# A change to a kernel

A Trainium2 kernel in raw Bass. Each change is traced through the code before it is run; then its result is given, and at the end why.

## The inputs

The reference program's inputs, by name, type and shape:

~~~text
x: float32 [32, 128, 144]
cond_1152: float32 [32, 144]
L0_cond_W_qkv: float32 [144, 432]
L0_cond_b_qkv: float32 [432]
L0_cond_W_proj: float32 [144, 144]
L0_cond_b_proj: float32 [144]
L0_cond_W_fc1: float32 [144, 576]
L0_cond_b_fc1: float32 [576]
L0_cond_W_fc2: float32 [576, 144]
L0_cond_b_fc2: float32 [144]
L0_cond_W_ada: float32 [144, 864]
L0_cond_b_ada: float32 [864]
L1_cond_w_adaln: float32 [144, 864]
L1_cond_b_adaln: float32 [864]
L1_cond_w_qkv: float32 [144, 432]
L1_cond_b_qkv: float32 [432]
L1_cond_w_proj: float32 [144, 144]
L1_cond_b_proj: float32 [144]
L1_cond_w_gate: float32 [144, 4]
L1_cond_w1: float32 [4, 144, 576]
L1_cond_b1: float32 [4, 576]
L1_cond_w2: float32 [4, 576, 144]
L1_cond_b2: float32 [4, 144]
L2_cond_ln1_w: float32 [144]
L2_cond_ln1_b: float32 [144]
L2_cond_wq: float32 [144, 144]
L2_cond_wk: float32 [144, 144]
L2_cond_wv: float32 [144, 144]
L2_cond_wo: float32 [144, 144]
L2_cond_wo_b: float32 [144]
L2_cond_ln2_w: float32 [144]
L2_cond_ln2_b: float32 [144]
L2_cond_fc1_w: float32 [144, 576]
L2_cond_fc1_b: float32 [576]
L2_cond_fc2_w: float32 [576, 144]
L2_cond_fc2_b: float32 [144]
L2_cond_ada_w: float32 [144, 864]
L2_cond_ada_b: float32 [864]
L3_cond_P: float32 [144, 64]
L3_cond_W: float32 [2016, 144]
L3_cond_b: float32 [2016]
~~~

## The kernel

This version passes the check below. Parts that the changes do not touch are left out, as marked.

~~~python
import numpy as np
import concourse.bass as bass
from concourse import mybir
from contextlib import ExitStack
F32 = mybir.dt.float32
F32R = mybir.dt.float32r
ALU = mybir.AluOpType
ACT = mybir.ActivationFunctionType
AX = mybir.AxisListType
NB, T, C = 32, 128, 144
NH, HD = 16, 9
LAYERS = 3
C0 = 128
C1 = C - C0 + 1
S3 = 3 * C1
XW = C0 + S3
G, HG, HP = 4, 4, 32
WQKV = 2 * G * 128 + C
WC = 3 * C
FF = 4 * C
NE = 4
EXPERTS = (1, NE, 1)
FTILES = ((5,), (5, 4, 5, 4), (5,))
FTOT = tuple(sum(f) for f in FTILES)
WM = (FF, NE * FF + NE, FF)
WMX = max(WM)
# ... lines 27 to 29 left out
MT = 4
NM = NB // MT
NP = NB // 2
NL = NP + MT // 2
RD = 64
# ... lines 35 to 38 left out
K_ID, K_MQ, K_MK, K_MH, K_MW, K_IOTA, K_EYE, K_SGN, K_LOW = 0, 128, 129, 130, 131, 132, 133, 197, 261
K_N = K_LOW + NE * NE
FWD, BWD = 15, 6
RADD = bass.bass_isa.ReduceOp.add
def wait(eng, sem, value):
    if isinstance(value, int) and value <= 0:
        return
    eng.wait_ge(sem, value)
def cut(start, size):
    return slice(start, start + size) if isinstance(start, int) else bass.ds(start, size)
def program(nc, d, out, gates_dram, skew_dram):
    ctx = ExitStack()
    with ctx:
        def sb(name, shape, dt=F32):
            return ctx.enter_context(nc.sbuf_tensor(name, shape, dt))
        def sem(name):
            return ctx.enter_context(nc.semaphore(name))
        X = sb("X", [128, NB * C])
        K = sb("K", [128, K_N])
        ident = K[:, K_ID:K_ID + 128]
# ... lines 59 to 68 left out
        Ahi, Alo = sb("Ahi", [C0, WC], F32R), sb("Alo", [C0, WC], F32R)
        AW3 = sb("AW3", [128, WC], F32R)
        Mhi, Mlo = sb("Mhi", [C0, WMX], F32R), sb("Mlo", [C0, WMX], F32R)
        MW3 = sb("MW3", [128, WMX], F32R)
        wp0, wp1 = sb("wp0", [C0, 2, C]), sb("wp1", [128, 2, C])
        A4 = sb("A4", [128, NHALF * RD])[:, :]
# ... lines 75 to 91 stand in the diff
        BIG = sb("BIG", [128, 10240 + 2 * WMX])
        VAf = sb("VA", [128, 4 * NH * HP + 32])
        VA = VAf[:, 0:4 * NH * HP].rearrange("p (b h w) -> p b h w", b=4, h=NH)
        def V_heads(slot):
            half = 8 * HP + HD + 1
            return VAf[:, slot * NH * HP:slot * NH * HP + 2 * half].rearrange("p (j n) -> p j n", j=2)[:, :, 0:8 * HP]\
                .rearrange("p j (h w) -> p j h w", w=HP)[:, :, :, 0:HD]
# ... lines 99 to 101 left out
        oT = BIG[:, 5410:5922].rearrange("p (b n) -> p b n", b=2)
# ... lines 103 to 124 left out
        qprod, qtau, qdiag = sb("qprod", [128, 2, C]), sb("qtau", [128, RD]), sb("qdiag", [128, RD])
        qs, qc = sb("qscalars", [128, 8]), sb("qexponents", [128, 2])
# ... lines 127 to 133 stand in the diff
        SW1 += [BIG[0:C1, 4608:5120], crow[0:C1, :, :].rearrange("p l c -> p (l c)")[:, 0:512],
                gate[0:C1, :, :].rearrange("p b c -> p (b c)")[:, 0:512], b2[0:C1, :, :].rearrange("p e c -> p (e c)")[:, 0:512]]
# ... lines 136 to 143 left out
        PS = [PSA[:, 0:512], PSA[:, 512:1024], PSB[:, 0:512], PSB[:, 512:1024]]
# ... lines 145 to 154 left out
            sem("columns_turned"), sem("columns_ready"))
        s_cln = sem("columns_steps")
# ... lines 157 to 165 stand in the diff
        pv_done, ot_ev = sem("pv_done"), sem("ot_copied")
        otr_done, rs_done, norm_done = sem("o_back"), sem("rsum_done"), sem("o_normalised")
        ot2_done, oT_ev = sem("o_transposed"), sem("oT_copied")
# ... lines 169 to 176 left out
        g_tp, g_row = sem("router_product"), sem("router_rows_ready")
        m_gate = [sem("mlp_gate_loaded0"), sem("mlp_gate_loaded1")]
        q_ld, q_step, qr_done = sem("p_loaded"), sem("qr_step"), sem("u_ready")
        q_ps, q_at, q_row = sem("p_transposed"), sem("p_rows_ready"), [sem("column_broadcast0"), sem("column_broadcast1")]
# ... lines 181 to 187 left out
        def load_rows(eng, dst, rows, s):
            eng.dma_start(dst[0:C1 - 1, :], rows[C0:C, :]).then_inc(s, 16)
            eng.dma_start(dst[C1 - 1:C1, :], rows[C:C + 1, :]).then_inc(s, 16)
# ... lines 191 to 199 left out
        def n_h(l, mlp):
            return l * (NP + NM + 1) + mlp * (NP + 1)
# ... lines 202 to 209 left out
        def qkv_bank(pn, s):
            return PS[3 if pn % NP == 0 and s else 4]
        def turn_bank(pn, j):
            return PS[5 if j == 3 else 4]
        def tail_bank(b):
            return PS[3 if b == NB - 2 else 7]
        def compact(t, rows):
            qk = t[0:rows, 0:2 * G * 128].rearrange("p (h w) -> p h w", w=HP)[:, :, 0:HD]
# ... lines 218 to 223 stand in the diff
            sp.dma_start(ctmp[:, 0, :], d["cond_t"][0:C0, :]).then_inc(ld_cond, 16)
            sp.dma_start(ctmp[0:C - C0, 1, :], d["cond_t"][C0:C, :]).then_inc(ld_cond, 16)
            sp.dma_start(K[:, :], d["consts"]).then_inc(ld_cond, 16)
# ... lines 227 to 237 left out
            def load_wp(l):
                for n in range(NH):
                    h, at = 8 * (n % 2) + 4 * (n // 4 % 2) + 2 * (n // 8) + n // 2 % 2, HD * n
                    rows = max(0, min(HD, C0 - at))
                    if rows:
                        sp.dma_start(wp0[at:at + rows, l % 2, :], d[f"wp{l}"][HD * h:HD * h + rows, :]).then_inc(ld_wp, 16)
                    if rows < HD:
                        at = max(at, C0) - C0
                        sp.dma_start(wp1[at:at + HD - rows, l % 2, :], d[f"wp{l}"][HD * h + rows:HD * h + HD, :]).then_inc(ld_wp, 16)
                sp.dma_start(wp1[C - C0:C1, l % 2, :], d[f"wp{l}"][C:C + 1, :]).then_inc(ld_wp, 16)
# ... lines 248 to 252 left out
            sp.dma_start(lnc[0:S3, 4:8], d["ln_col"][C0:XW, :]).then_inc(ld_ln, 16)
# ... lines 254 to 257 left out
            for l in range(LAYERS):
# ... lines 259 to 261 left out
                wait(sp, f2_done, n_unit(l) * MT)
                nt = EXPERTS[l] * FT
                sp.dma_start(w2[:, 0:nt, :], d[f"w2_{l}"].rearrange("(t p) c -> p t c", p=128)).then_inc(ld_w2, 16)
                if l == 1:
                    sp.dma_start(b2[:, :, :].rearrange("p e c -> p (e c)"),
                                 d["b2_1"].rearrange("o e c -> o (e c)").broadcast_to([128, NE * C])).then_inc(ld_w2, 16)
# ... lines 268 to 271 left out
                def load_mlp_gate(m, par):
                    wait(sp, res_done, n_batch(l, 1) + MT * (m - 1) if m > 1 else n_batch(l, 0))
                    for s in range(MT):
                        sp.dma_start(mgate[:, par, s * C:(s + 1) * C],
                                     gates_dram[cut(MT * m + s, 1), (2 * l + 1) * C:(2 * l + 2) * C]
                                     .broadcast_to([128, C])).then_inc(m_gate[par], 16)
# ... lines 278 to 288 left out
                if l == 1:
                    for s in range(2):
                        sp.dma_start(P0[s * RD:(s + 1) * RD, :].rearrange("i (n j) -> i n j", n=NHALF),
                                     skew_dram[s * NHALF:(s + 1) * NHALF, :].rearrange("n (i j) -> i n j", i=RD)).then_inc(sk_ld, 16)
# ... lines 293 to 313 left out
        def _(dve):
            V = nc.vector
            V.memset(sc1[:, :], 1.0).then_inc(s_silu, 1)
# ... lines 317 to 322 stand in the diff
            dve.wait_ge(s_silu, 2)
            V.reciprocal(ctmp[:, 2, :], ctmp[:, 2, :])
# ... lines 325 to 328 left out
            for q in range(4):
                last = V.memset(onec[q * NB:(q + 1) * NB, :], float(q % 2))
# ... lines 331 to 337 stand in the diff
                dve.wait_ge(va_set, 2)
                for j in range(2):
                    at = j * (HD + 1) + HD
# ... lines 341 to 345 left out
            def columns(l, ps):
                dve.wait_ge(s_ct, 1 if l == 0 else LAYERS)
                V.tensor_copy(col0[:, l, :, :], ps[:, 0:128].rearrange("p (k n) -> p k n", k=4))
                V.tensor_copy(col1[:, l, :, :], ps[0:S3, 128:256].rearrange("p (k n) -> p k n", k=4)).then_inc(s_cev, 1)
# ... lines 350 to 367 left out
            def qkv_split(l):
# ... lines 369 to 371 left out
                hi, lo, w3 = (t[:, 0:2 * C].rearrange("p (h w) -> p h w", w=HD) for t in (Ahi, Alo, AW3))
                V.tensor_tensor(lo, qk, hi.bitcast(F32), ALU.subtract)
                V.tensor_tensor(Alo[:, 2 * C:WC], v, Ahi[:, 2 * C:WC].bitcast(F32), ALU.subtract).then_inc(a_split, 1)
# ... lines 375 to 378 left out
            def mlp_split(l, q):
# ... lines 380 to 383 left out
                V.tensor_tensor(Mlo[:, at], wr[:, at], Mhi[:, at].bitcast(F32), ALU.subtract).then_inc(m_split, 1)
# ... lines 385 to 420 left out
            def normalise(b, slot):
                mu, rs = mean[:, cut(b, 1)], rstd[:, cut(b, 1)]
                V.tensor_scalar(xh[:, slot, 0:C0], xb(b, 0, C0), mu, rs, ALU.subtract, ALU.mult)
# ... lines 424 to 433 stand in the diff
                dve.wait_ge(y_read, ny + 1)
                V.tensor_tensor(xb(b), xb(b), ytmp[:, b % 2, :], ALU.add).then_inc(x_new, 1)
                dve.wait_ge(x_new, n + 1)
                dve.wait_ge(s_const, 1)
                V.bn_stats(st6[:, cut(b, 1), :], xb(b)).then_inc(res_done, 1)
# ... lines 439 to 452 stand in the diff
                                    PSA[:, :].rearrange("p (r g k) -> p r g k", r=2, g=G),
                                    AX.X, ALU.max, negate=True).then_inc(max_done, 1)
                def max_row(b, u):
                    dve.wait_ge(mt_done, NB * l + b + 1)
                    q = Q[:, u // 2, :, (u % 2) * 128:(u % 2) * 128 + 128]
                    V.tensor_tensor(q, q.bitcast(F32), PS[5][:, 0:128].rearrange("p (o n) -> p o n", o=1).broadcast_to([128, G, 128]),
# ... lines 459 to 462 left out
                def inverse_sums(b, u):
                    dve.wait_ge(otr_done, NB * l + b + 1)
                    V.reciprocal(rsum[:, u % 2, :].rearrange("p (s j) -> p s j", j=2), back_heads(b)[:, :, :, HD]).then_inc(rs_done, 1)
# ... lines 466 to 473 left out
                def pair(i, dev=None, stats=None, late=None):
                    def at(lag):
                        return 0 <= i - lag < NB // 2
                    def step(k):
# ... lines 478 to 544 left out
                def passage(rows, low, ones):
# ... lines 546 to 565 left out
                return pair, qk_low, h_second, passage
            def mlp(l, nxt):
                if nxt:
                    next_pair, next_low, next_second, next_passage = nxt
                def mlp_rows(m, par, part=range(MT)):
                    for s in part:
                        normalise(MT * m + s, MT * par + s)
# ... lines 573 to 579 stand in the diff
                        rt[:, 0:16], rt[:, 16:80], rt[:, 80:144], rt[:, 144:160], rt[:, 160:176], rt[:, 176:192],
                        rt[:, 192:208], rt[:, 208:224], rt[:, 224:228], rt[:, 228:232], rt[:, 232:236], rt[:, 236:240],
                        rt[:, 240:256])
                    def q4(a):
                        return a.rearrange("p (s e j) -> p s e j", s=MT, e=NE)
                    lj = lg.rearrange("p (s o j) -> p s o j", s=MT, o=1).broadcast_to([128, MT, NE, NE])
                    le = lg.rearrange("p (s e o) -> p s e o", s=MT, o=1).broadcast_to([128, MT, NE, NE])
                    low = K[:, K_LOW:K_N].rearrange("p (o e j) -> p o e j", o=1, e=NE).broadcast_to([128, MT, NE, NE])
                    if not first:
                        dve.wait_ge(g_th, m + 1)
                        dve.wait_ge(g_steps, n0 + 10)
# ... lines 591 to 593 left out
                        dve.wait_ge(g_steps, n0 + 11)
                        V.tensor_tensor(cw, t0, t1, ALU.add).then_inc(g_steps, 1)
                        dve.wait_ge(g_steps, n0 + 12)
# ... lines 597 to 599 left out
                    dve.wait_ge(g_steps, n0 + 1)
                    V.tensor_tensor(q4(gt), lj, le, ALU.is_gt)
                    V.tensor_tensor(q4(eq), lj, le, ALU.is_equal).then_inc(g_steps, 1)
                    dve.wait_ge(g_steps, n0 + 2)
                    V.tensor_tensor(q4(eq), q4(eq), low, ALU.mult).then_inc(g_steps, 1)
                    dve.wait_ge(g_steps, n0 + 3)
                    V.tensor_tensor(gt, gt, eq, ALU.add).then_inc(g_steps, 1)
                    dve.wait_ge(g_steps, n0 + 4)
                    V.tensor_reduce(rk, gt.rearrange("p (a j) -> p a j", j=NE), AX.X, ALU.add).then_inc(g_steps, 1)
                    dve.wait_ge(g_steps, n0 + 5)
                    V.tensor_scalar(r0, rk, 0.0, 0.5, ALU.is_equal, ALU.mult)
                    V.tensor_scalar(r1, rk, 1.0, 0.5, ALU.is_equal, ALU.mult).then_inc(g_steps, 1)
                    dve.wait_ge(g_steps, n0 + 6)
                    V.tensor_tensor(t0, r0, lg, ALU.mult)
                    V.tensor_tensor(t1, r1, lg, ALU.mult).then_inc(g_steps, 1)
                    dve.wait_ge(g_steps, n0 + 7)
                    V.tensor_reduce(m0, t0.rearrange("p (s e) -> p s e", s=MT), AX.X, ALU.add)
                    V.tensor_reduce(m1, t1.rearrange("p (s e) -> p s e", s=MT), AX.X, ALU.add).then_inc(g_steps, 1)
                    dve.wait_ge(g_steps, n0 + 8)
                    V.tensor_tensor(df, m0, m1, ALU.subtract).then_inc(g_steps, 1)
# ... lines 620 to 673 left out
                def expert_sums(m, e, batches, gate_par=None, gr=None):
# ... lines 675 to 677 left out
                    for s in batches:
                        n = (n_unit(l) + EXPERTS[l] * m + e) * MT + s
                        ps = PS[6 + s % 2][:, 0:C]
# ... lines 681 to 701 left out
                def mlp_out(m, par, gr, part=range(MT)):
                    last_n = (n_unit(l) + EXPERTS[l] * (m + 1)) * MT
                    n0 = n_batch(l, 1) + MT * m
# ... lines 705 to 825 left out
            attentions = [attention(l) for l in range(LAYERS)]
            for l in range(LAYERS):
                pair, passage = attentions[l][0], attentions[l][3]
                rows, low, step, mlp_out = mlp(l, attentions[l + 1] if l + 1 < LAYERS else None)
# ... lines 830 to 860 left out
        def _(act):
            S = nc.scalar
            act.wait_ge(ld_cond, 48)
            S.activation(ctmp[:, 2, :], ctmp[:, 0, :], ACT.Exp, scale=-1.0).then_inc(s_e, 1)
            S.activation(ctmp[0:C - C0, 3, :], ctmp[0:C - C0, 1, :], ACT.Exp, scale=-1.0).then_inc(s_e, 1)
# ... lines 866 to 870 left out
            def column_rows(l, ps):
                act.wait_ge(s_cps, l + 1)
                S.activation(crow[:, l, :], ps[:, 0:XW], ACT.Identity, bias=onec[:, 0:1]).then_inc(s_crow, 1)
            column_rows(0, PS[0])
            act.wait_ge(q_ps, 1)
            S.activation(QA[:, :], PS[6][:, 0:C], ACT.Copy).then_inc(q_at, 1)
# ... lines 877 to 881 left out
            def mlp_cast(l, q):
# ... lines 883 to 887 left out
                S.activation(Mhi[:, at], wr[:, at], ACT.Copy).then_inc(m_cast, 1)
                S.activation(MW3[0:S3, at], wr3[:, at], ACT.Copy).then_inc(m_cast, 1)
            def qkv_cast(l):
                wr, wr3 = raw(WQKV)
                act.wait_ge(ld_wq, 112 * (l + 1))
                wait(act, qkv_ps, NB * l)
                for t, (qk, v) in ((Ahi, compact(wr, C0)), (AW3[0:S3, :], compact(wr3, S3))):
                    S.activation(t[:, 0:2 * C].rearrange("p (h w) -> p h w", w=HD), qk, ACT.Copy)
                    S.activation(t[:, 2 * C:WC], v, ACT.Copy).then_inc(a_cast, 1)
            def setup_rest():
# ... lines 898 to 901 left out
                S.activation(gate_rows, PS[6][:, 0:GT], ACT.Copy).then_inc(s_gev, 1)
            def skew_copies():
                act.wait_ge(sk_ps, 2)
                for h in range(2):
                    S.activation(SV[:, h * 512:(h + 1) * 512], PS[2 + h][:, :], ACT.Copy).then_inc(sk_ev, 1)
# ... lines 907 to 919 stand in the diff
                    act.wait_ge(hf_ready, n_h(l, 0) + P + 1)
                    if P >= 2:
# ... lines 922 to 930 stand in the diff
                    wait(act, qk_turn, 4 * pn - 2 + 2 * s if pn else 0)
                    if n < 2:
# ... lines 933 to 946 stand in the diff
                    wait(act, s2_done, 4 * (pn - 2) + 2 * s + 2)
                    S.activation((Q, KK)[j % 2][:, pn % 2, :, s * 128:(s + 1) * 128],
                                 turn_bank(pn, j)[:, :].rearrange("p (g n) -> p g n", g=G), ACT.Copy).then_inc(qk_rd, 1)
                def exps(b, u, a):
                    act.wait_ge(s2_done, 2 * (NB * l + b) + 2 - a)
                    if b == 0:
                        wait(act, f2_done, n_unit(l) * MT)
                    if l == 1 and b == 0:
                        act.wait_ge(sk_st, 64)
                    wait(act, pv_done, NB * l + b - 1)
                    S.activation(PT[:, u % 2, a, :], PSB[:, :], ACT.Exp, scale=float(HD) ** -0.5).then_inc(exp_done, 1)
                def out_copy(b, u):
                    n = NB * l + b
                    act.wait_ge(pv_done, n + 1)
                    wait(act, otr_done, n - 1)
                    S.activation(OTs[:, u % 2, :], PS[6][:, 0:256], ACT.Copy).then_inc(ot_ev, 1)
                def oT_copy(b, u):
# ... lines 964 to 971 stand in the diff
                    e, o, pn = 2 * i, 2 * i + 1, NP * l + i
# ... lines 973 to 980 stand in the diff
                        oT_copy(e - 4, e % 2)
                    if last:
                        exps(o - 2, o % 2, 1)
                    if at(0):
                        qk_copy(pn, 2)
                    if at(1):
                        out_copy(e - 2, e % 2)
                    if at(0):
# ... lines 989 to 995 stand in the diff
                        oT_copy(o - 4, o % 2)
                    if at(-1):
                        qk_copy(pn + 1, 0)
# ... lines 999 to 1010 left out
                def passage(gelus, modulate, cast):
# ... lines 1012 to 1019 left out
                    gelus(0, 0, 0, range(1, 2))
                    modulate(1, range(2))
                    out_copy(b + 3, 1)
                    oT_copy(b + 2, 0)
                    gelus(0, 0, 0, range(2, 4))
# ... lines 1025 to 1038 stand in the diff
                gelu = ACT.Gelu if l == 2 else ACT.Gelu_apprx_tanh
                def mlp_modulate(m, part=range(MT)):
# ... lines 1041 to 1059 stand in the diff
                def gelus(m, par, e, part=None):
                    j0 = sum(FTILES[l][:e])
                    for j in range(j0, j0 + FTILES[l][e]) if part is None else part:
                        n = n_f1(l) + FTOT[l] * m + j
                        act.wait_ge(f1_done, n + 1)
                        if m:
                            wait(act, f2_done, (n_unit(l) + (4 * (m - 1) + 2 + e // 2 * 2 if l == 1 else m - 1)) * MT)
# ... lines 1067 to 1070 left out
                        S.activation(hm[0:rows, slot, :], PS[(par * FTOT[l] + j) % 2][0:rows, :], gelu).then_inc(gelu_done, 1)
                def mlp_step(m, par):
# ... lines 1073 to 1076 left out
                    act.wait_ge(g_tp, m + 1)
                    S.activation(logits, PS[2][0:NE, :], ACT.Copy).then_inc(g_row, 1)
# ... lines 1079 to 1081 left out
                    S.activation(rt[:, 236:240], rt[:, 232:236], ACT.Tanh).then_inc(g_th, 1)
# ... lines 1083 to 1093 left out
                def x_copy(q):
                    act.wait_ge(t_ps, q + 1)
                    wait(act, z_ps, q - 1)
                    at = (q % 2) * 512
                    S.activation(xT0[:, at:at + 512], PS[2][:, :], ACT.Copy)
                    S.activation(xT1[:, at:at + 512], PS[3][0:C - C0, :], ACT.Copy).then_inc(t_ev, 1)
# ... lines 1100 to 1139 left out
            attentions = [attention(l) for l in range(LAYERS)]
            qkv_cast(0)
            for l in range(LAYERS):
                pair = attentions[l][0]
                gelus, modulate, cast, step = mlp(l, attentions[l + 1] if l + 1 < LAYERS else None)
                if l == 0:
                    pair(-2)
                    pair(-1)
                for i in range(NP):
# ... lines 1149 to 1155 stand in the diff
        def _(pe):
            mm = nc.tensor.matmul
            def column_products(l, ps):
                for src, s, first in ((AC0, sc0, True), (AC1, sc1, False)):
                    for kind in range(4):
                        last = mm(ps[kind * NB:(kind + 1) * NB, 0:XW], s[:, :], src[l][:, kind * XW:(kind + 1) * XW],
                                  start=first, stop=not first)
                last.then_inc(s_cps, 1)
            def columns_turn(l, ps):
                pe.wait_ge(s_crow, l + 1)
                nc.tensor.transpose(ps[:, 0:128], crow[:, l, 0:C0], ident)
                nc.tensor.transpose(ps[0:S3, 128:256], crow[:, l, C0:XW], ident).then_inc(s_ct, 1)
# ... lines 1168 to 1185 left out
            column_products(0, PS[0])
            pe.wait_ge(q_ld, 64)
# ... lines 1188 to 1196 stand in the diff
                        a, b = b, a
                    last = mm(o, a, b, start=(k == 0), stop=(k == 3))
                return last
            def attention(l):
                def turn(P, par):
                    pe.wait_ge(xh_ready, n_batch(l, 0) + 2 * P + (4 if P == NL - 1 else 2))
                    if P < 2:
                        wait(pe, hf_ready, n_h(l, 0) + P)
                    else:
                        pe.wait_ge(mrow, NB * l + 2 * P - 3)
# ... lines 1207 to 1211 left out
                def qkv_product(P, s):
                    pn = NP * l + P
                    pe.wait_ge(h_ready, n_h(l, 0) + P + 1)
                    if P:
                        pe.wait_ge(qk_rd, 4 * pn - 1 + 3 * s)
                    else:
                        wait(pe, qk_rd, 4 * pn)
# ... lines 1219 to 1237 stand in the diff
                        wait(pe, max_done, 2 * (NB * l + b1) + a)
                    if b2 is not None:
                        pe.wait_ge(mrow, NB * l + b2 + 1)
                        wait(pe, exp_done, 2 * (NB * l + b2) + a)
                    for g in range(G):
                        for r in range(2):
                            if b1 is not None:
                                rows, q0, par = slice(HP * (2 * a + r), HP * (2 * a + r + 1)), (b1 % 2) * 128, b1 // 2 % 2
                                one = mm(PS[r][:, g * 128:(g + 1) * 128], Q[rows, par, g, q0:q0 + 128],
                                         KK[rows, par, g, q0:q0 + 128], start=True, stop=True)
                                if g == G - 1 and r == 1:
                                    one.then_inc(s1_done, 1)
# ... lines 1250 to 1256 left out
                def pv(b, u, a):
# ... lines 1258 to 1260 left out
                    if a == 1:
                        wait(pe, ot_ev, n)
                        pe.wait_ge(v_ev, n + 1)
# ... lines 1264 to 1271 left out
                def max_turn(b):
                    pe.wait_ge(max_done, 2 * (NB * l + b + 1))
                    if b % 2 == 0:
                        pe.wait_ge(qk_rd, 4 * (NP * l + b // 2 + 1))
                    else:
                        pe.wait_ge(hf_ready, n_h(l, 0) + b // 2 + 3)
                    nc.tensor.transpose(PS[5][:, 0:128], nmax, ident).then_inc(mt_done, 1)
# ... lines 1279 to 1296 left out
                def pair(i):
                    def at(lag):
                        return 0 <= i - lag < NB // 2
# ... lines 1300 to 1349 left out
                def passage(first, turn_rows):
# ... lines 1351 to 1360 left out
                    pe.wait_ge(h_ready, n_h(l, 0) + NL)
# ... lines 1362 to 1379 left out
            def mlp(l, nxt):
                if nxt:
                    next_pair, next_turn, next_product, next_qk, next_passage = nxt
                def turn_rows(m, par):
                    pe.wait_ge(xh_ready, n_batch(l, 1) + MT * (m + 1))
                    pe.wait_ge(hf_ready, n_h(l, 1) + m)
                    if m == 1:
                        pe.wait_ge(mrow, NB * (l + 1))
                        pe.wait_ge(qk_rd, 4 * NP * (l + 1))
                    for s in range(MT):
                        slot = MT * par + s
                        nc.tensor.transpose(PS[5][:, s * 128:(s + 1) * 128], xh[:, slot, 0:C0], ident)
                        last = nc.tensor.transpose(PS[4][0:S3, s * 128:(s + 1) * 128], xh[:, slot, C0:XW], ident)
                    last.then_inc(xt_done, 1)
                def first(m, par, e, part=None):
                    j0 = sum(FTILES[l][:e])
                    for j in range(j0, j0 + FTILES[l][e]) if part is None else (j0 + part,):
                        n = n_f1(l) + FTOT[l] * m + j
# ... lines 1398 to 1404 stand in the diff
                    k = at - (at > 4)
                    if not 0 < m < NM or at == 4 or k >= 4 + 2 * SQUARINGS:
# ... lines 1407 to 1415 left out
                    for half in range(2):
                        for n in range(NHALF // 2):
                            at = n * RD
                            for s in range(2):
                                rows, bank = slice(s * RD, (s + 1) * RD), (half + s) % 2
                                here = slice(bank * 512 + at, bank * 512 + at + RD)
                                last = mm(PS[2 + bank][rows, at:at + RD], a[rows, here], b[rows, here], start=True, stop=True)
                    last.then_inc(r_ps, 1)
# ... lines 1424 to 1430 stand in the diff
                        last = nc.tensor.transpose(PS[2][:, s * NE:(s + 1) * NE], logits[:, s * 128:(s + 1) * 128], ident[0:NE, 0:NE])
                    last.then_inc(g_ps, 1)
                def second(m, par, e, part=None):
                    t0 = (9 * e) // 2
                    pe.wait_ge(gelu_done, n_f1(l) + FTOT[l] * m + min(t0 + FT, FTOT[l]))
                    for s in range(MT) if part is None else (part,):
# ... lines 1437 to 1439 left out
                        wait(pe, acc_done, n - 1)
# ... lines 1441 to 1447 left out
                def mlp_step(m, par):
                    if m:
                        pe.wait_ge(h_ready, n_h(l, 1) + m + 1)
# ... lines 1451 to 1554 left out
            attentions = [attention(l) for l in range(LAYERS)]
            for l in range(LAYERS):
                pair = attentions[l][0]
                first, turn_rows, step = mlp(l, attentions[l + 1] if l + 1 < LAYERS else None)
# ... lines 1559 to 1565 left out
                for i in range(NP):
                    if i == 0:
                        pe.wait_ge(va_zero, 2)
                        pe.wait_ge(va_set, 1 if l < 2 else 3)
                        wait(pe, gelu_done, n_f1(l))
                    if i == 1:
                        pe.wait_ge(ld_wp, 288 * (l + 1))
                        wait(pe, acc_done, n_unit(l) * MT)
# ... lines 1574 to 1586 left out
        def _(pool):
            R = nc.gpsimd
            for k in range(2):
                pool.dma_start(QP[:, 0, k * RD:(k + 1) * RD], d["P"][0:C0, :]).then_inc(q_ld, 16)
                pool.dma_start(QP[0:C - C0, 1, k * RD:(k + 1) * RD], d["P"][C0:C, :]).then_inc(q_ld, 16)
            R.memset(UT[:, RD:C], 0.0)
            R.memset(qc[:, 0:1], 0.5)
            R.memset(qc[:, 1:2], -1.0).then_inc(q_step, 1)
# ... lines 1595 to 1605 stand in the diff
                at = j * (HD + 1) + HD
                last = R.memset(VA[:, :, 8 * j:8 * j + 8, at:at + 1], 1.0)
            last.then_inc(va_zero, 1)
            pool.wait_ge(q_step, 2)
            pool.wait_ge(q_at, 1)
# ... lines 1611 to 1710 left out
        for kind in (0, 1, 3, 4):
# ... lines 1712 to 1746 left out
        at = (e % 2) * 64
# ... lines 1748 to 1772 left out
~~~

## The check

Each version is built for the chip and then run in the instruction-level simulator with its race detector on. The run must end, and the outputs must be finite and agree with the reference within bounds. A version can fail by a data race, a semaphore race, a deadlock, NaN or inf, wrong values, a read of memory that it has not written, or a refusal by the build. The simulator fills memory that was never written with NaN and refuses most reads of bytes that still belong to an earlier tile. The race detector takes semaphore waits and drains, with what follows from them, as order. Queue order serves between TensorE's matmuls and transposes, except in the row-tile case below; on another engine it does not order a compute instruction's write after an earlier compute instruction's read, whatever the distance. It also counts as data races, when nothing orders them, two engines on one PSUM bank and 32-partition quadrant, reads included; two matmuls from different row tiles of one tiling mode into one bank and quadrant; and two Pool instructions in which different Q7 cores both read or both write the same 16 partitions, the cores being counted from each operand's start partition. A wait on an engine's compute instruction covers its earlier compute instructions. Most reads of SBUF or PSUM bytes last written under another tensor's name are refused, padding included.

## Change 1, to the kernel above

~~~diff
--- before.py
+++ after.py
@@ -75,17 +75,25 @@
         w2 = sb("w2", [128, NE * FT, C])
         b2 = sb("b2", [128, NE, C])
         xh = sb("xh", [128, 2 * MT, XW])
-        hf = sb("hf", [128, MT * 128])
-        hs = sb("hs", [S3, MT * 128])
-        hshi = sb("hshi", [S3, MT * 128], F32R)
-        hhi, hlo = sb("hhi", [128, 2, MT * 128], F32R), sb("hlo", [128, 2, MT * 128], F32R)
+        HB = MT * 128
+        hfs = sb("hfs", [128, 2 * HB])
+        hhs = sb("hhs", [128, 3 * HB], F32R)
+        hlo = sb("hlo", [128, 2, HB], F32R)
         h3 = sb("h3", [128, 2, MT * 128], F32R)
         Q = sb("Q", [128, 2, G, 256], F32R)
         KK = sb("KK", [128, 2, G, 256], F32R)
-        qtf = sb("qt", [128, 2 * 2 * NH * HP + HP], F32R)
-        qt = qtf[:, 0:2 * 2 * NH * HP].rearrange("p (s k h w) -> p s k h w", s=2, k=2, h=NH)
-        qt_dup = [qtf[:, at:at + 2 * 521].rearrange("p (k r) -> p k r", k=2)[:, :, 0:NH * HP]
-                  .rearrange("p k (h w) -> p k h w", h=NH)[:, :, :, 0:HD] for at in (HD, 2 * NH * HP + HD)]
+        QS = NH * HP
+        QK = QS + HP
+        qtf = sb("qt", [128, 2 * (QK + QS) + 2 * HP], F32R)
+        def qt_heads(s, q_at, k_at, width):
+            step, at = QK + k_at - q_at, s * (QK + QS) + q_at
+            return qtf[:, at:at + 2 * step].rearrange("p (k r) -> p k r", k=2)[:, :, 0:QS]\
+                .rearrange("p k (h w) -> p k h w", h=NH)[:, :, :, 0:width]
+        qt_high = [qt_heads(s, 0, HD, 2 * HD) for s in range(2)]
+        qt_low = [qt_heads(s, 2 * HD, 0, HD) for s in range(2)]
+        def qt_block(s, k, g):
+            at = s * (QK + QS) + k * QK + g * HG * HP
+            return qtf[:, at:at + HG * HP]
         gate = sb("gate", [128, 4, C])
         ytmp = sb("ytmp", [128, 2, C])
         mgate = sb("mgate", [128, 2, MT * C])
@@ -127,7 +135,7 @@
         qtree = [sb(f"qtree{n}", [128, 2, n]) for n in (72, 36, 18, 9, 4, 2, 1)]
         v_rows = skew_dram.rearrange("a b -> (a b)")[0:RD * C].rearrange("(k c) -> k c", c=C)
         QP = qprod[:, :, 0:2 * RD]
-        QU, qupd = sb("QU", [128, 2, RD]), sb("qupdate", [128, C])
+        QU, qupd = sb("QU", [128, 2, RD]), qtree[0][:, :, :].rearrange("p n c -> p (n c)")
         SKH = RD * RD // 2
         SW0 = (BIG[:, 2560:2560 + SKH], BIG[:, RAW0 + 2 * WQKV:RAW0 + 2 * WQKV + SKH])
         SW1 = [w2f[:, FT * C + n * 512:FT * C + (n + 1) * 512] for n in range(4)]
@@ -157,9 +165,9 @@
         s_st0, s_var, s_ln = sem("first_stats"), sem("variance_ready"), sem("rstd_steps")
         xh_ready, xt_done = sem("xh_ready"), sem("xt_done")
         hf_ready, hhi_ready, h_ready = sem("hf_ready"), sem("hhi_ready"), sem("h_ready")
-        qkv_ps, qk_hi, qk_lo, v_ev, va_set = (sem("qkv_product"), sem("qk_high"), sem("qk_low"), sem("v_ready"), sem("va_set"))
-        h3_set, va_zero = sem("h3_set"), sem("values_cleared")
-        qk_turn, qk_rd, qk_dup, qt_set = sem("qk_turned"), sem("qk_ready"), sem("qk_doubled"), sem("qt_set")
+        qkv_ps, qk_lo, v_ev, va_set = (sem("qkv_product"), sem("qk_low"), sem("v_ready"), sem("va_set"))
+        h3_set, va_zero, s_hfs = sem("h3_set"), sem("values_cleared"), sem("modulated_cleared")
+        qk_turn, qk_rd, qt_set = sem("qk_turned"), sem("qk_ready"), sem("qt_set")
         s1_done, max_done = sem("s1_done"), sem("max_done")
         mt_done, mrow = sem("max_transposed"), sem("max_row_written")
         s2_done, exp_done = sem("s2_done"), sem("exp_done")
@@ -218,6 +226,13 @@
             return qk, t[0:rows, 2 * G * 128:WQKV]
         def xb(b, lo=0, hi=C):
             return X[:, cut(b * C + lo, hi - lo)]
+        def pair_at(P):
+            if P >= NP:
+                n0 = 256 * (P - NP)
+                return (n0, HB + n0), (n0, HB + n0)
+            return ((0, 256), (256, HB)) if P % 2 == 0 else ((HB + 256, HB), (2 * HB, HB + 256))
+        def group_at(par):
+            return ((0, HB), (0, HB)) if par == 0 else ((HB, 0), (2 * HB, HB))
         block = ctx.enter_context(nc.Block())
         @block.sync
         def _(sp):
@@ -317,6 +332,7 @@
             V.memset(AW3[:, :].bitcast(F32), 0.0)
             V.memset(wp1[:, :, :], 0.0).then_inc(s_const, 1)
             V.memset(xh[:, :, :], 1.0)
+            V.memset(hfs[:, :], 0.0).then_inc(s_hfs, 1)
             dve.wait_ge(s_e, 2)
             V.tensor_scalar(ctmp[:, 2, :], ctmp[:, 2, :], 1.0, None, ALU.add)
             V.tensor_scalar(ctmp[0:C - C0, 3, :], ctmp[0:C - C0, 3, :], 1.0, None, ALU.add).then_inc(s_silu, 1)
@@ -331,7 +347,6 @@
             last.then_inc(s_const, 1)
             def constant_parts():
                 V.memset(nmax, 0.0)
-                V.memset(oT[:, :, :], 0.0)
                 V.memset(oq[:, :, C:C + 1], 1.0).then_inc(va_set, 1)
             def values_clear():
                 V.memset(VA[:, :, :, :], 0.0).then_inc(va_set, 1)
@@ -424,10 +439,11 @@
                 tail = xh[:, slot, C0:XW].rearrange("p (k c) -> p k c", k=3)[:, :, 0:C1 - 1]
                 src = xb(b, C0, C).rearrange("p (o c) -> p o c", o=1).broadcast_to([128, 3, C1 - 1])
                 V.tensor_scalar(tail, src, mu, rs, ALU.subtract, ALU.mult).then_inc(xh_ready, 1)
-            def low_parts(par, n0, n1):
-                V.tensor_tensor(hlo[:, par, n0:n1], hf[:, n0:n1], hhi[:, par, n0:n1].bitcast(F32), ALU.subtract)
-                V.scalar_tensor_tensor(h3[0:S3, par, n0:n1], hshi[:, n0:n1].bitcast(F32), K[0:S3, K_MH:K_MH + 1], hs[:, n0:n1],
-                                       ALU.mult, ALU.add).then_inc(h_ready, 1)
+            def low_parts(at, par, n0, n):
+                (f, t), (hi, thi) = at
+                V.tensor_tensor(hlo[:, par, n0:n0 + n], hfs[:, f:f + n], hhs[:, hi:hi + n].bitcast(F32), ALU.subtract)
+                V.scalar_tensor_tensor(h3[0:S3, par, n0:n0 + n], hhs[0:S3, thi:thi + n].bitcast(F32), K[0:S3, K_MH:K_MH + 1],
+                                       hfs[0:S3, t:t + n], ALU.mult, ALU.add).then_inc(h_ready, 1)
             def gated(y_ps, g, b):
                 V.tensor_tensor(ytmp[:, b % 2, :], y_ps, g, ALU.mult).then_inc(y_read, 1)
             def added(ny, n, b):
@@ -439,14 +455,11 @@
             def attention(l):
                 def h_second(P):
                     dve.wait_ge(hhi_ready, n_h(l, 0) + P + 1)
-                    n0 = 256 * (P == NP + 1)
-                    low_parts(0 if P >= NP else P % 2, n0, n0 + 256)
+                    low_parts(pair_at(P), 0 if P >= NP else P % 2, 256 * (P == NP + 1), 256)
                 def qk_low(pn, s):
                     dve.wait_ge(v_ev, 2 * pn + s + 1)
                     ps = qkv_bank(pn, s)[:, 0:2 * C].rearrange("p (k h w) -> p k h w", k=2, h=NH)
-                    for k, at in ((0, 2 * HD), (1, HD)):
-                        last = V.tensor_tensor(qt[:, s, k, :, at:at + HD], ps[:, k], qt[:, s, k, :, 0:HD].bitcast(F32), ALU.subtract)
-                    last.then_inc(qk_lo, 1)
+                    V.tensor_tensor(qt_low[s], ps, qt_high[s][:, :, :, 0:HD].bitcast(F32), ALU.subtract).then_inc(qk_lo, 1)
                 def row_max(b, a):
                     dve.wait_ge(s1_done, 2 * (NB * l + b) + a + 1)
                     V.tensor_reduce(nmax.rearrange("p (s w) -> p s w", w=HP)[:, 2 * a:2 * a + 2, 3 * HD:3 * HD + G],
@@ -573,7 +586,7 @@
                 def mlp_low(m, par):
                     dve.wait_ge(hhi_ready, n_h(l, 1) + m + 1)
                     wait(dve, f1_done, n_f1(l) + FTOT[l] * (m - 1))
-                    low_parts(par, 0, 512)
+                    low_parts(group_at(par), par, 0, HB)
                 def router(m, first):
                     n0 = 12 * m
                     lg, gt, eq, rk, r0, r1, t0, t1, m0, m1, df, th, cw = (
@@ -907,13 +920,15 @@
             def attention(l):
                 def h_modulate(P):
                     act.wait_ge(xt_done, n_h(l, 0) + P + 1)
-                    wait(act, h_ready, n_h(l, 0) + P)
-                    n0, kind = 256 * (P == NP + 1), 2 * (P >= NP)
+                    wait(act, h_ready, n_h(l, 0) + (max(P - 1, 0) if P < NP else P))
+                    if n_h(l, 0) + P == 0:
+                        act.wait_ge(s_hfs, 1)
+                    (f, t), kind = pair_at(P)[0], 2 * (P >= NP)
                     for s in range(2):
                         b = (2 * P + s) % NB
-                        S.activation(hf[:, n0 + s * 128:n0 + (s + 1) * 128], PS[5][:, s * 128:(s + 1) * 128], ACT.Identity,
+                        S.activation(hfs[:, f + s * 128:f + (s + 1) * 128], PS[5][:, s * 128:(s + 1) * 128], ACT.Identity,
                                      scale=col0[:, l, kind + 1, b:b + 1], bias=col0[:, l, kind, b:b + 1])
-                        last = S.activation(hs[:, n0 + s * 128:n0 + (s + 1) * 128], PS[5][0:S3, 256 + s * 128:256 + (s + 1) * 128],
+                        last = S.activation(hfs[0:S3, t + s * 128:t + (s + 1) * 128], PS[5][0:S3, 256 + s * 128:256 + (s + 1) * 128],
                                             ACT.Identity, scale=col1[:, l, kind + 1, b:b + 1], bias=col1[:, l, kind, b:b + 1])
                     last.then_inc(hf_ready, 1)
                 def h_high(P):
@@ -922,9 +937,13 @@
                         act.wait_ge(qkv_ps, 2 * (NP * l + min(P, NP) - 1))
                     else:
                         wait(act, f1_done, n_f1(l) - FTOT[l - 1] * (1 - P))
-                    n0 = 256 * (P == NP + 1)
-                    S.activation(hhi[:, 0 if P >= NP else P % 2, n0:n0 + 256], hf[:, n0:n0 + 256], ACT.Copy)
-                    S.activation(hshi[:, n0:n0 + 256], hs[:, n0:n0 + 256], ACT.Copy).then_inc(hhi_ready, 1)
+                    (f, t), (hi, thi) = pair_at(P)
+                    if P >= NP:
+                        S.activation(hhs[:, hi:hi + 256], hfs[:, f:f + 256], ACT.Copy)
+                        S.activation(hhs[0:S3, thi:thi + 256], hfs[0:S3, t:t + 256], ACT.Copy).then_inc(hhi_ready, 1)
+                    else:
+                        S.activation(hhs[:, min(hi, thi):min(hi, thi) + 512], hfs[:, min(f, t):min(f, t) + 512], ACT.Copy)\
+                            .then_inc(hhi_ready, 1)
                 def qkv_high(pn, s):
                     n, ps = 2 * pn + s, qkv_bank(pn, s)
                     act.wait_ge(qkv_ps, n + 1)
@@ -933,14 +952,10 @@
                         act.wait_ge(qt_set, 2)
                     if pn % NP == 0:
                         act.wait_ge(va_zero, 1) if l < 2 else act.wait_ge(va_set, 2)
-                    src = ps[:, 0:2 * C].rearrange("p (k h w) -> p k h w", k=2, h=NH)
-                    S.activation(qt[:, s, :, :, 0:HD], src, ACT.Copy).then_inc(qk_hi, 1)
+                    src = ps[:, 0:2 * C].rearrange("p (k h o w) -> p k h o w", k=2, h=NH, o=1).broadcast_to([128, 2, NH, 2, HD])
+                    S.activation(qt_high[s].rearrange("p k h (o w) -> p k h o w", o=2), src, ACT.Copy)
                     S.activation(V_heads(n % 4), ps[:, 2 * C:WC].rearrange("p (j h w) -> p j h w", j=2, h=8), ACT.Copy)\
                         .then_inc(v_ev, 1)
-                def qk_double(pn, s):
-                    n = 2 * pn + s
-                    act.wait_ge(qk_hi, n + 1)
-                    S.activation(qt_dup[s], qt[:, s, :, :, 0:HD].bitcast(F32), ACT.Copy).then_inc(qk_dup, 1)
                 def qk_copy(pn, j):
                     s, n = j // 2, 4 * pn + j
                     act.wait_ge(qk_turn, n + 1)
@@ -964,8 +979,7 @@
                     n = NB * l + b
                     act.wait_ge(ot2_done, n + 1)
                     wait(act, y_done, n - 1)
-                    S.activation(oT[:, u % 2, 0:128], tail_bank(b)[:, 0:128], ACT.Copy)
-                    S.activation(oT[0:C1, u % 2, 128:256], tail_bank(b)[0:C1, 128:256], ACT.Copy).then_inc(oT_ev, 1)
+                    S.activation(oT[:, u % 2, :], tail_bank(b)[:, 0:256], ACT.Copy).then_inc(oT_ev, 1)
                 def pair(i, rest=None):
                     def at(lag):
                         return 0 <= i - lag < NB // 2
@@ -973,8 +987,6 @@
                     last = 0 <= o - 2 < NB
                     if 0 <= i + 1 < NL:
                         h_high(i + 1)
-                    if at(0):
-                        qk_double(pn, 1)
                     if rest:
                         rest()
                     if at(2):
@@ -989,7 +1001,6 @@
                         qk_copy(pn, 3)
                     if at(-1):
                         qkv_high(pn + 1, 0)
-                        qk_double(pn + 1, 0)
                     if last:
                         exps(o - 2, o % 2, 0)
                     if 0 <= o - 4 < NB:
@@ -1025,14 +1036,13 @@
                     modulate(1, range(2, MT))
                     oT_copy(b + 3, 1)
                     cast(1, 1)
-                return pair, h_modulate, h_high, qkv_high, qk_double, qk_copy, passage
+                return pair, h_modulate, h_high, qkv_high, qk_copy, passage
             def mlp(l, nxt):
                 if nxt:
-                    next_pair, next_modulate, next_high, next_qkv_high, next_double, next_copy, next_passage = nxt
+                    next_pair, next_modulate, next_high, next_qkv_high, next_copy, next_passage = nxt
                 def next_first():
                     for s in range(2):
                         next_qkv_high(NP * (l + 1), s)
-                    next_double(NP * (l + 1), 0)
                     for j in range(2):
                         next_copy(NP * (l + 1), j)
                     next_modulate(1)
@@ -1041,19 +1051,20 @@
                     if part[0] == 0:
                         act.wait_ge(xt_done, n_h(l, 1) + m + 1)
                         wait(act, h_ready, n_h(l, 1) + m)
+                    f, t = group_at(m % 2)[0]
                     for s in part:
                         b, at = MT * m + s, slice(s * 128, (s + 1) * 128)
-                        S.activation(hf[:, at], PS[5][:, at], ACT.Identity,
+                        S.activation(hfs[:, f + s * 128:f + (s + 1) * 128], PS[5][:, at], ACT.Identity,
                                      scale=col0[:, l, 3, cut(b, 1)], bias=col0[:, l, 2, cut(b, 1)])
-                        last = S.activation(hs[:, at], PS[4][0:S3, at], ACT.Identity,
+                        last = S.activation(hfs[0:S3, t + s * 128:t + (s + 1) * 128], PS[4][0:S3, at], ACT.Identity,
                                             scale=col1[:, l, 3, cut(b, 1)], bias=col1[:, l, 2, cut(b, 1)])
                     if part[-1] == MT - 1:
                         last.then_inc(hf_ready, 1)
                 def mlp_cast_h(m, par):
                     act.wait_ge(hf_ready, n_h(l, 1) + m + 1)
                     wait(act, f1_done, n_f1(l) + FTOT[l] * (m - 1))
-                    S.activation(hhi[:, par, :], hf[:, :], ACT.Copy)
-                    S.activation(hshi[:, :], hs[:, :], ACT.Copy).then_inc(hhi_ready, 1)
+                    hi = par * HB
+                    S.activation(hhs[:, hi:hi + 2 * HB], hfs[:, :], ACT.Copy).then_inc(hhi_ready, 1)
                 def mlp_high(m, par):
                     mlp_modulate(m)
                     mlp_cast_h(m, par)
@@ -1149,7 +1160,7 @@
                     pair(i, rest=setup_rest if l == 0 and i == 0 else None)
                     if i in (2, 3, 4, 5):
                         mlp_cast(l, i - 2)
-                attentions[l][6](gelus, modulate, cast)
+                attentions[l][5](gelus, modulate, cast)
                 for m in range(NM + 2 * (l == LAYERS - 1)):
                     step(m, m % 2)
         @block.tensor
@@ -1188,9 +1199,10 @@
             nc.tensor.transpose(PS[6][:, 0:C0], QP[:, 0, :], ident)
             nc.tensor.transpose(PS[6][:, C0:C], QP[0:C - C0, 1, :], ident[0:C - C0, 0:C - C0]).then_inc(q_ps, 1)
             columns_turn(0, PS[1])
-            def split_product(o, weights, w, par, n0, n, weights_moving=False):
+            def split_product(o, weights, w, hi, par, n0, n, weights_moving=False):
                 high, low, stacked = weights
-                pairs = ((high[:, w], hhi[:, par, n0:n0 + n]), (low[:, w], hhi[:, par, n0:n0 + n]),
+                hhi = hhs[:, hi + n0:hi + n0 + n]
+                pairs = ((high[:, w], hhi), (low[:, w], hhi),
                          (high[:, w], hlo[:, par, n0:n0 + n]), (stacked[:, w], h3[:, par, n0:n0 + n]))
                 for k, (a, b) in enumerate(pairs):
                     if weights_moving:
@@ -1219,19 +1231,18 @@
                         pe.wait_ge(a_split, 2 * l + 2)
                         if l == 1 and s == 1:
                             pe.wait_ge(sk_ev, 2)
-                    split_product(qkv_bank(pn, s)[:, 0:WC], (Ahi, Alo, AW3), slice(0, WC), P % 2, s * 128, 128,
+                    split_product(qkv_bank(pn, s)[:, 0:WC], (Ahi, Alo, AW3), slice(0, WC), pair_at(P)[1][0], P % 2, s * 128, 128,
                                   weights_moving=True).then_inc(qkv_ps, 1)
                 def qk_turned(P, j):
                     pn, s = NP * l + P, j // 2
                     pe.wait_ge(qk_lo, 2 * pn + s + 1)
-                    pe.wait_ge(qk_dup, 2 * pn + s + 1)
                     if j == 1 or j == 2:
                         pe.wait_ge(qk_rd, 4 * pn + j)
                     elif j == 3:
                         pe.wait_ge(mrow, NB * l + 2 * P) if P else pe.wait_ge(hf_ready, n_h(l, 0) + 2)
                     for g in range(G):
                         last = nc.tensor.transpose(turn_bank(pn, j)[:, g * 128:(g + 1) * 128],
-                                                   qt[:, s, j % 2, 4 * g:4 * g + 4, :].rearrange("p h w -> p (h w)").bitcast(F32), ident)
+                                                   qt_block(s, j % 2, g).bitcast(F32), ident)
                     last.then_inc(qk_turn, 1)
                 def scores(b1, b2, a):
                     if b1 is not None:
@@ -1398,7 +1409,7 @@
                         wait(pe, gelu_done, n - 1)
                         rows = 64 if l != 1 and j == 4 else 128
                         w0 = 128 * j
-                        split_product(PS[(par * FTOT[l] + j) % 2][0:rows, :], (Mhi, Mlo, MW3), slice(w0, w0 + rows), par, 0, 512)\
+                        split_product(PS[(par * FTOT[l] + j) % 2][0:rows, :], (Mhi, Mlo, MW3), slice(w0, w0 + rows), group_at(par)[1][0], par, 0, 512)\
                             .then_inc(f1_done, 1)
                 def exponent(m, w):
                     at = 3 * (m - 1) + w
@@ -1424,7 +1435,7 @@
                 def router(m, par):
                     if m > 1:
                         pe.wait_ge(r_ev, 6 if m == 2 else n_exp(min(3 * (m - 1) - 1, 4 + 2 * SQUARINGS) - 1))
-                    split_product(PS[2][0:NE, :], (Mhi, Mlo, MW3), slice(NE * FF, WM[1]), par, 0, 512).then_inc(g_tp, 1)
+                    split_product(PS[2][0:NE, :], (Mhi, Mlo, MW3), slice(NE * FF, WM[1]), group_at(par)[1][0], par, 0, 512).then_inc(g_tp, 1)
                 def router_turn(m):
                     pe.wait_ge(g_row, m + 1)
                     for s in range(MT):
@@ -1595,11 +1606,13 @@
             pool.wait_ge(ld_cond, 48)
             R.tensor_scalar(UT[:, 0:RD], K[:, K_SGN:K_SGN + RD], 0.0, None, ALU.is_equal).then_inc(q_step, 1)
             R.memset(h3[:, :, :].bitcast(F32), 0.0).then_inc(h3_set, 1)
-            R.memset(qt[:, :, :, :, :].bitcast(F32), 0.0).then_inc(qt_set, 1)
+            R.memset(qtf[:, :].bitcast(F32), 0.0).then_inc(qt_set, 1)
             R.memset(VA[:, :, :, :], 0.0).then_inc(va_zero, 1)
             pool.wait_ge(qt_set, 1)
             for g in range(G):
-                last = R.memset(qt[:, :, 1, HG * g:HG * g + HG, 3 * HD + g:3 * HD + g + 1].bitcast(F32), 1.0)
+                for s in range(2):
+                    one = qt_block(s, 1, g).rearrange("p (h w) -> p h w", h=HG)[:, :, 3 * HD + g:3 * HD + g + 1]
+                    last = R.memset(one.bitcast(F32), 1.0)
             last.then_inc(qt_set, 1)
             pool.wait_ge(va_zero, 1)
             for j in range(2):
~~~

### Trace

1. Hunks in order.
- 75: `hf`, `hs` merge into `hfs` [128, 1024]; `hhi`, `hshi` into `hhs` [128, 1536]; `qtf` is laid out anew with `qt_high`, `qt_low`, `qt_block`.
- 127: `qupd` becomes a view of `qtree[0]`.
- 157: `qk_hi`, `qk_dup` go; `s_hfs` is new.
- 218: `pair_at`, `group_at` give offsets.
- 317: DVE memset of `hfs`.
- 331: the memset of `oT` goes.
- 424, 439, 573: `low_parts` takes offsets; `qk_low` is one instruction.
- 907, 922: `h_modulate` waits less on `h_ready`; `h_high` is one 512-wide copy for P < NP.
- 933 to 1025: `qkv_high` writes the high part twice by broadcast; `qk_double` goes; `oT_copy` reads 128 partitions × 256 columns.
- 1041, 1149: the MLP uses `group_at`; one 1024-wide cast; tuple index 5.
- 1188 to 1424: TensorE reads `hhs` and `qt_block`; the `qk_dup` wait goes.
- 1595: Pool memsets follow the new `qtf`.

2. Bounds of `qtf`. QS = 512, QK = 544, size 2·1056 + 64 = 2176. `qt_high[1]`: at 1056, step 544 + 9 = 553, end 2162. `qt_low[1]`: at 1056 + 18 = 1074, step 526, end 2126. Both fit. The k = 1 start of `qt_high[0]` is 553 = QK + 9; of `qt_low[0]` it is 18 + 526 = 544 = QK.

3. Layout per head. New Q: hi at 0:9, hi at 9:18, lo at 18:27. New K: lo at 0:9, hi at 9:27. Old step 521 gave Q dup at 9:18 and K dup at 9 + 521 = 530 = 512 + 18, so Q = (hi, hi, lo), K = (hi, lo, hi). The new dot product is hi·lo + hi·hi + lo·hi, the same three terms. `qt_high[s][:, :, :, 0:HD]` is the first hi copy for both k. The ones go to column 27 + g of the K block, as before; 27..30 lies outside 0:27, so no copy overwrites them.

4. Removed waits on `qt`. `qk_turned` keeps `pe.wait_ge(qk_lo, 2 * pn + s + 1)`; `qk_low` waits on `v_ev`, incremented by the ACT instruction after the broadcast copy, and a wait covers earlier ACT instructions. The rewrite stays behind `wait(act, qk_turn, 4 * pn - 2 + 2 * s ...)`. The eight Pool memsets of ones all start at partition 0, so each core keeps its partitions. Ordered.

5. Is the new copy in `qkv_high` a legal operand? The source is `[128, 2, NH, 2, HD]` with steps 144, 9, 0, 1; k and h merge (144 = 16·9), leaving three free dims. The destination has steps 553, 32, then o and w, which merge into 18 contiguous: three free dims. As written both carry four free dims. The Trainium skill, page "SBUF — State Buffer", says an operand is a start address with step and count pairs in a 4-D tensor layout; how many free dims an activation takes, the Trainium skill does not say. The passing code shows only three free dims on ACT. A build refusal is possible, not shown.

6. `hfs` offsets in attention. Even P: f = 0:256, t = 256:512; hi = 256:512, thi = 512:768, so the copy `hfs[0:512]` → `hhs[256:768]` maps both. Odd P: f = 768, t = 512; hi = 1024, thi = 768; `hfs[512:1024]` → `hhs[768:1280]` puts t at 768 and f at 1024. Correct. C1 = 17, S3 = 51: rows 51..127 of the t region are read by the wide copy. They are written by the memset, and `act.wait_ge(s_hfs, 1)` at l = 0, P = 0 orders it; `hf_ready` then covers it for `h_high`.

7. The weaker `h_ready` wait. For P < NP the wait is n_h + P − 1, so `h_second(P-2)`, the DVE reader of the same parity, is done; it waited on `hhi_ready` of P − 2, so the ACT read is also ordered. P = 0 waits n_h(l,0): all earlier low parts. P = 1 waits the same count and writes 512:1024, last read by the previous MLP group, covered. P = 16 waits n_h + 16, writes 0:256 and 512:768: pairs 14 and 15 are done. P = 17 waits n_h + 17, writes 256:512 and 768:1024. With NL = 18, n_h(l,1) = n_h(l,0) + 17 disagrees: two extra pairs would give 18. The line `pe.wait_ge(h_ready, n_h(l, 0) + NL)` together with NP + NM + 1 = 25 = 18 + 7 resolves it: pairs 16 and 17 form MLP group 0, counted twice, and group m ≥ 1 has index 17 + m + 1.

8. `hhs` rewrites against readers. `h_high(P)`, 2 ≤ P < NP, waits `qkv_ps` 2(P − 1): products of P − 2 done, same region. DVE's read by `h_second(P-2)` is covered through step 7. P = 16 writes 0:256 and 512:768 (thi of pair 14, DVE done). P = 17 writes 256:512 (pair 14, wait 2·15 covers) and 768:1024 (thi of 15, DVE done). Pair 15's hi at 1024:1280 is untouched until `mlp_cast_h(1, 1)` writes 512:1536; its waits are `hf_ready`, after `h_ready` n_h(l,0) + 18, and after `xt_done`, a TensorE increment issued after `qk_rd` 4·NP·(l+1), which covers the products of pair 15. Group par 0 uses hi 0:512, thi 512:1024; par 1 uses thi 512:1024, hi 1024:1536, with `hfs` t at 0 and f at 512: the mapping holds. The shared thi region is read only by DVE, ordered by `h_ready`.

9. Next layer's pairs 0 and 1. Pair 0 writes 256:768 after `f1_done` n_f1(l) − FTOT: group 6 (par 0, hi 0:512) done. Pair 1 writes 768:1280 after n_f1(l): group 7 (hi 1024:1536) done. The parities match the old ones. The router's reads precede on the TensorE queue in code that is left out.

10. `oT_copy`. It now reads `tail_bank(b)[:, 128:256]` on all 128 partitions; the old code read only 0:C1 there and zeroed the rest of `oT`. Does anyone write partitions 17..127 of PS[7], columns 128:256, before b = 0? No hunk changes the transposes behind `ot2_done`, so they plausibly still write 17 rows. Those transposes, lines 1279 to 1296, are left out. Printed use of PS[7] in the MLP: `PS[6 + s % 2][:, 0:C]` in `expert_sums`, a DVE read (columns 0:144, later than layer 0's attention); the write behind it is left out. Setup products and the QR section are left out, so an earlier full write cannot be confirmed. If unwritten, the check refuses the copy as a read of memory not written; the old memset suggests the projection reads all 128 rows against the zeroed `wp1`. If written with finite data, the zeros of `wp1` cancel it. All four quadrants are now touched, and the extra quadrants add possible bank conflicts with DVE on bank 7, whose lines are left out.

11. `qupd` alias. `qtree[0]` is [128, 2, 72] = 144 = C columns, same tensor name. Its users are in the Pool block, lines 1611 to 1710, left out; with `q_step` waits between steps nothing printed shows an unordered pair.

12. Space. Old h buffers 512·3 + 1024 = 2560 words, new 1024 + 1536 = 2560; `qtf` +96, `qupd` −144. No growth.

13. Weighing. Offsets, bounds and waits for `hfs`, `hhs` and `qtf` close on printed lines, the riskiest being the weaker `h_ready` wait, closed by the parity split of `pair_at`. Open points are the four-dim activation (build), the widened PSUM read in `oT_copy` (unwritten read), and the `qupd` alias. None is shown to fail by a printed line; the widened read is the likeliest fault. The forecast is a pass with moderate confidence.

Verdict before the run: it passes the check (chance of passing: 57 in 100).

### Result

The version passed the check. It also gave the right result on a Trainium2 chip.

## Why change 1 passed

A near version failed with a data race:

~~~text
PsumBankConflict: PSUM bank conflict (core 0): DVE READ(PS4) and the earlier Activation READ(PS4) both use PSUM bank 4, partitions 0-31, and nothing orders them: the earlier instruction is Activation instruction #31 and engine DVE is only synchronized with Activation instructions through #30.
Prior Instruction I-5158 : ACT Activation out=[dt.float32@VA_set:[[2080, 128], [266, 2], [32, 8], [1, 9]]] in=[dt.float32@PS4_set+288:[[512, 128], [1, 144]], 0, 1, 0] func=ActivationFunctionType.Copy  update:S[v_ready]++1
[cut]
~~~

From that version to this one:

~~~diff
--- before.py
+++ after.py
@@ -166,5 +166,5 @@
         xh_ready, xt_done = sem("xh_ready"), sem("xt_done")
         hf_ready, hhi_ready, h_ready = sem("hf_ready"), sem("hhi_ready"), sem("h_ready")
-        qkv_ps, qk_hi, qk_lo, v_ev, va_set = (sem("qkv_product"), sem("qk_high"), sem("qk_low"), sem("v_ready"), sem("va_set"))
+        qkv_ps, qk_lo, v_ev, va_set = (sem("qkv_product"), sem("qk_low"), sem("v_ready"), sem("va_set"))
         h3_set, va_zero, s_hfs = sem("h3_set"), sem("values_cleared"), sem("modulated_cleared")
         qk_turn, qk_rd, qt_set = sem("qk_turned"), sem("qk_ready"), sem("qt_set")
@@ -458,5 +458,5 @@
                     low_parts(pair_at(P), 0 if P >= NP else P % 2, 256 * (P == NP + 1), 256)
                 def qk_low(pn, s):
-                    dve.wait_ge(qk_hi, 2 * pn + s + 1)
+                    dve.wait_ge(v_ev, 2 * pn + s + 1)
                     ps = qkv_bank(pn, s)[:, 0:2 * C].rearrange("p (k h w) -> p k h w", k=2, h=NH)
                     V.tensor_tensor(qt_low[s], ps, qt_high[s][:, :, :, 0:HD].bitcast(F32), ALU.subtract).then_inc(qk_lo, 1)
@@ -954,5 +954,5 @@
                         act.wait_ge(va_zero, 1) if l < 2 else act.wait_ge(va_set, 2)
                     src = ps[:, 0:2 * C].rearrange("p (k h o w) -> p k h o w", k=2, h=NH, o=1).broadcast_to([128, 2, NH, 2, HD])
-                    S.activation(qt_high[s].rearrange("p k h (o w) -> p k h o w", o=2), src, ACT.Copy).then_inc(qk_hi, 1)
+                    S.activation(qt_high[s].rearrange("p k h (o w) -> p k h o w", o=2), src, ACT.Copy)
                     S.activation(V_heads(n % 4), ps[:, 2 * C:WC].rearrange("p (j h w) -> p j h w", j=2, h=8), ACT.Copy)\
                         .then_inc(v_ev, 1)
@@ -1237,5 +1237,4 @@
                     pn, s = NP * l + P, j // 2
                     pe.wait_ge(qk_lo, 2 * pn + s + 1)
-                    pe.wait_ge(v_ev, 2 * pn + s + 1)
                     if j == 1 or j == 2:
                         pe.wait_ge(qk_rd, 4 * pn + j)
~~~

The tight place is the qkv PSUM bank. `qkv_high` reads it twice on ACT: first columns `0:2 * C` into `qt_high[s]`, then `ps[:, 2 * C:WC]` (288:432) into `V_heads`. DVE's `qk_low` reads columns 0:288 of the same bank. The Trainium skill, page "PSUM — Partial Sum Buffer", states that two engines on one bank and quadrant collide, reads against reads and disjoint columns included.

The line that keeps it right is `dve.wait_ge(v_ev, 2 * pn + s + 1)`, which the kernel already had before this change. `v_ev` rides on the second ACT copy, so DVE starts after both ACT reads.

The near version waited on `qk_hi`, incremented by the first copy only. Its message matches: DVE is synchronized with Activation through #30, while #31, I-5158, reads `PS4_set+288` for 144 columns into `VA` and updates `v_ready`. The DVE reader is cut from the message; the only DVE line that differs is the wait in `qk_low`, and with it moved to `v_ev` the version passes. The near version's `pe.wait_ge(v_ev, ...)` held only TensorE. Here `qk_lo` carries that order to `qk_turned`, so that wait can go. The near version on a chip: not run.

The trace in hindsight. Step 4 decided it: `qk_low` waits on `v_ev`. It used that wait for `qtf` only and never named the ACT–DVE conflict on bank 4 that the wait prevents.

One clause of step 7 holds only as a count from one: "group m ≥ 1 has index 17 + m + 1". `mlp_low` waits `n_h(l, 1) + m + 1`, so group m is the (17 + m + 1)-th in its layer and, counted from zero, has index 17 + m; group 1 waits `h_ready` `n_h(l, 0) + 18`.

The pass settles the doubts of steps 5, 10 and 11: the broadcast copy builds, and neither the widened `oT_copy` nor the `qupd` view fails. Step 10 is false in "the extra quadrants add possible bank conflicts": the old `oT_copy` already read `tail_bank(b)[:, 0:128]` on all 128 partitions, so no quadrant is added. Step 10 also guessed at left-out transposes; steps 9 and 11 rested on left-out lines.

To carry over. When semaphores are merged or moved around a PSUM bank that ScalarE and VectorE both read, check that VectorE's wait covers, directly or through another engine's waits, ScalarE's last access before it to that bank and quadrant, not only the copy whose output it consumes; disjoint columns do not separate the two reads.
